# A change to a kernel

A Trainium2 kernel in raw Bass. Each change is traced through the code before it is run; then its result is given, and at the end why.

## The inputs

From the reference program:

~~~python
kernel_name = 'mk_audio_tower_d4_tok_audfeat768_r4_72995f'
~~~

The reference program's inputs, by name, type and shape:

~~~text
x: float32 [32, 125, 192]
L0_tok_gamma: float32 [192]
L0_tok_beta: float32 [192]
L0_tok_w: float32 [192]
L0_tok_b: float32 [1]
L0_attn_proj: float32 [64, 16]
L0_attn_ln1_g: float32 [192]
L0_attn_ln1_b: float32 [192]
L0_attn_ln2_g: float32 [192]
L0_attn_ln2_b: float32 [192]
L0_attn_W1: float32 [192, 768]
L0_attn_b1: float32 [768]
L0_attn_W2: float32 [768, 192]
L0_attn_b2: float32 [192]
L0_ffn_w1: float32 [192, 96]
L0_ffn_b1: float32 [96]
L0_ffn_w2: float32 [96, 8]
L0_ffn_b2: float32 [8]
L0_ffn_down_w: float32 [8, 192, 256]
L0_ffn_down_b: float32 [8, 256]
L0_ffn_up_w: float32 [8, 256, 192]
L0_ffn_gamma: float32 [192]
L0_ffn_beta: float32 [192]
L1_attn_Wq: float32 [192, 192]
L1_attn_bq: float32 [192]
L1_attn_Wk: float32 [192, 192]
L1_attn_bk: float32 [192]
L1_attn_Wv: float32 [192, 192]
L1_attn_bv: float32 [192]
L1_attn_Wo: float32 [192, 192]
L1_attn_bo: float32 [192]
L1_ffn_router_w: float32 [192, 8]
L1_ffn_router_b: float32 [8]
L1_ffn_w1: float32 [8, 192, 512]
L1_ffn_w2: float32 [8, 192, 512]
L1_ffn_w3: float32 [8, 512, 192]
L2_attn_w_qkv: float32 [576, 192]
L2_attn_b_qkv: float32 [576]
L2_attn_w_proj: float32 [192, 192]
L2_attn_b_proj: float32 [192]
L2_attn_sw_qkv: float32 [576]
L2_attn_sw_proj: float32 [192]
L2_attn_s_a1: float32 [1]
L2_attn_s_attn: float32 [1]
L2_attn_s_a2: float32 [1]
L2_attn_s_a3: float32 [1]
L2_ffn_in_weight: float32 [768, 192]
L2_ffn_in_bias: float32 [768]
L2_ffn_out_weight: float32 [768, 192]
L3_attn_ln1_g: float32 [192]
L3_attn_ln1_b: float32 [192]
L3_attn_Wq: float32 [192, 192]
L3_attn_bq: float32 [192]
L3_attn_Wk: float32 [192, 16]
L3_attn_bk: float32 [16]
L3_attn_Wv: float32 [192, 16]
L3_attn_bv: float32 [16]
L3_attn_ln2_g: float32 [192]
L3_attn_ln2_b: float32 [192]
L3_attn_Wg: float32 [192, 8]
L3_attn_bg: float32 [8]
L3_attn_W1: float32 [8, 192, 768]
L3_attn_b1: float32 [8, 768]
L3_attn_W2: float32 [8, 768, 192]
L3_attn_b2: float32 [8, 192]
L3_ffn_gate_w: float32 [8, 192]
L3_ffn_w13: float32 [8, 1024, 192]
L3_ffn_w2: float32 [8, 192, 512]
L3_ffn_norm_w: float32 [8, 192]
~~~

## The kernel

This version passes the check below. Parts that the changes do not touch are left out, as marked.

~~~python
import math
from contextlib import ExitStack
import numpy as np
import concourse.bass as bass
from concourse import mybir
ALU = mybir.AluOpType
ACT = mybir.ActivationFunctionType
AX = mybir.AxisListType
F32 = mybir.dt.float32
BF16 = mybir.dt.bfloat16
I32 = mybir.dt.int32
I16 = mybir.dt.int16
# ... lines 13 to 17 left out
D = 192
TP = 128
KP = 96
HALVES = D // KP
HEADS = 12
# ... lines 23 to 27 left out
TOKENS = NB * NT
FULL = 128
REST = D - FULL
TN = -(-TOKENS // TP)
WIDTH = TN * TP
LAST = TOKENS - (TN - 1) * TP
SLOTS = 2
# ... lines 35 to 38 left out
        self.eng, self.sem, self.base, self.i, self.per, self.k = eng, sem, 0, None, 0, 0
# ... lines 40 to 60 left out
class Kit:
    def __init__(self, nc, dram, ctx):
        self.nc, self.dram, self.ctx, self.count, self.used = nc, dram, ctx, 0, []
# ... lines 64 to 66 left out
    def stage(self, what):
        if len(self.used) > 100:
            self.nc.clear_and_free_semaphores(self.used)
            self.nc.all_engine_barrier()
            self.used = []
        self.count += 1
        self.what = f"{self.count}_{what}_"
        return ExitStack()
    def sb(self, ctx, name, shape, dt=F32):
        return ctx.enter_context(self.nc.sbuf_tensor(getname(self, name), shape, dt))
    def ps(self, ctx, name, shape, dt=F32):
        return ctx.enter_context(self.nc.psum_tensor(getname(self, name), shape, dt))
    def sem(self, ctx, name):
        self.used.append(self.nc.alloc_semaphore(name=getname(self, name)))
        return self.used[-1]
# ... lines 82 to 84 left out
def norm_stage(kit, src, rows, dst=None, dst_t=None, g=None, b=None, rms=False, stats=None, after=(), loads=(), doubled=None):
    nc = kit.nc
    N = src.shape[1]
    with kit.stage("norm") as ctx:
# ... lines 89 to 91 left out
        stage = [kit.sb(ctx, f"stage{u}", [rows, D]) for u in range(SLOTS)]
# ... lines 93 to 95 left out
            kit.sem(ctx, n) for n in ("stats", "chain", "var_ready", "std_ready", "normed", "pe_done",
                                      "evacuated", "taken"))
        block = ctx.enter_context(nc.Block(no_gpsimd_drain=True))
        if after or loads or doubled is not None:
            @block.sync
            def _(sp):
                for arrived, to, of in loads:
                    sp.dma_start(to, of).then_inc(arrived, 16)
                if doubled is not None:
                    for sem, (a, z) in zip(doubled, DOUBLED):
                        sp.wait_ge(evacuated if g is None else taken, z)
                        sp.dma_start(dst_t[REST:FULL, 1, a * TP:z * TP], dst_t[0:REST, 1, a * TP:z * TP]).then_inc(sem, 16)
                for sem, count in after:
                    sp.wait_ge(sem, count)
# ... lines 110 to 200 left out
def doubling(kit, what):
    return [kit.nc.alloc_semaphore(name=f"{what}_doubled{q}") for q in range(len(DOUBLED))]
# ... lines 203 to 205 left out
def to_tiles(rows):
    return [(slice(0, TP), slice(0, TN - 1), rows[0:(TN - 1) * TP].rearrange("(i p) d -> p i d", p=TP)),
            (slice(0, LAST), slice(TN - 1, TN), rows[(TN - 1) * TP:TOKENS].rearrange("(i p) d -> p i d", i=1))]
LOADS = 8
# ... lines 210 to 213 left out
def choose_stage(kit, H, X1, Y, gb, proj):
    nc, dram = kit.nc, kit.dram
    with kit.stage("choose") as ctx:
# ... lines 217 to 233 left out
        loaded, rest_loaded = [kit.sem(ctx, f"loaded{q}") for q in range(LOADS)], kit.sem(ctx, "rest_loaded")
# ... lines 235 to 240 left out
        block = ctx.enter_context(nc.Block(no_gpsimd_drain=True))
# ... lines 242 to 379 left out
def mlp_weights(kit, ctx, what, w1, w2, b1, b2=None):
    sb = lambda n, s: ctx.enter_context(kit.nc.sbuf_tensor(f"{what}_{n}", s, F32))
# ... lines 382 to 388 left out
def mlp_stage(kit, what, XT, w, acc, func, stats, doubled, plus=None):
# ... lines 390 to 395 left out
    with kit.stage(what) as ctx:
# ... lines 397 to 399 left out
        first_done, hidden_done, y_done, added, summed, stats_done = (
            kit.sem(ctx, n) for n in ("first_done", "hidden_done", "y_done", "added", "summed", "stats_done"))
        block = ctx.enter_context(nc.Block(no_gpsimd_drain=True))
# ... lines 403 to 434 left out
        def _(act):
            nc.scalar.preload_act_table(func)
            for g in range(G):
                for m, t in enumerate(ORDER):
                    n = g * HT + m
                    act.wait_ge(first_done, n + 1)
                    if m == 0 and g >= 2:
                        act.wait_ge(y_done, 2 * (g - 1))
                    nc.scalar.activation(hidden[g % 2][:, t, :], first[m][:, 0:GT], func,
                                         bias=w["b1"][:, t:t + 1]).then_inc(hidden_done, 1)
        @block.vector
        def _(dve):
            v = nc.vector
            if plus is not None:
                v.tensor_tensor(acc[:], acc[:], plus[:], ALU.add).then_inc(summed, 1)
                dve.wait_ge(summed, 1)
                v.tensor_tensor(acc[:], acc[:], across(w["b2"][:], 1, TN), ALU.add).then_inc(summed, 1)
                dve.wait_ge(summed, 2)
# ... lines 453 to 458 left out
ROWS = TP
def tiles_for(choices):
    return -(-TOKENS * choices // ROWS) + 7
class Routing:
    def __init__(self, kit, ctx, what, choices, scaled, paired=True):
# ... lines 464 to 466 left out
        self.what, self.choices, self.scaled, self.tiles = what, choices, scaled, tiles_for(choices)
        sb = lambda n, s, dt=F32: ctx.enter_context(nc.sbuf_tensor(f"{what}_routing_{n}", s, dt))
# ... lines 469 to 474 left out
        self.results = nc.dram_tensor(f"{what}_results", (choices * WIDTH + self.tiles * ROWS, D), F32).ap()
def by_partition(rows, a=0, z=TN):
    of = rows.rearrange("(p i) d -> p i d", i=TN)
    cuts = [(slice(0, TP), slice(a, min(z, TN - 1)))] + ([(slice(0, LAST), slice(TN - 1, TN))] if z == TN else [])
    return [(p, i, of[p, i, :]) for p, i in cuts]
def dispatch_stage(kit, route, best=None, coef_of=None, cap=None):
    nc = kit.nc
    E, T, R = 8, route.tiles, route.choices
    NV = 2 if route.scaled else 1
    with kit.stage(route.what + "_dispatch") as ctx:
        before = kit.sb(ctx, "before", [TP, TP])
# ... lines 486 to 515 left out
        block = ctx.enter_context(nc.Block(no_gpsimd_drain=True))
# ... lines 517 to 541 left out
            def _(sp):
                sp.wait_ge(route.saved, 16 * route.saves)
# ... lines 544 to 632 left out
class Experts:
    def __init__(self, kit, ctx, what, w1, w2, gated=False, b1=None, b2=None, nw=None):
        nc = kit.nc
        sb = lambda n, s, dt=F32: ctx.enter_context(nc.sbuf_tensor(f"{what}_experts_{n}", s, dt))
# ... lines 637 to 642 left out
        self.loaded = nc.alloc_semaphore(name=f"{what}_experts_loaded")
        self.loads = 16 * (self.E + (b2 is not None) + (self.b1_cols is not None))
    def pending(self):
        loads = [(self.loaded, self.w2[:, e], self.w2_dram[e].rearrange("(t r) w -> r t w", r=128)) for e in range(self.E)]
        if self.b2 is not None:
            loads.append((self.loaded, self.b2_rows[:].rearrange("p e w -> p (e w)"),
                          self.b2.rearrange("e w -> (e w)").partition_broadcast(TP)))
        if self.b1_cols is not None:
            loads.append((self.loaded, self.b1_cols[:], self.b1))
        return loads
def routed_mlp_stage(kit, what, route, ex, func, low=False, g=None, b=None, ahead=None, beside=None):
    nc = kit.nc
    T, HT, GATES, E = route.tiles, ex.HT, 2 if ex.gated else 1, ex.E
    BANKS = 2 if HT == 2 else -(-HT // 4)
    NX, NY, NW, LAG = 16, 4, 3, 12
# ... lines 658 to 660 left out
    LOADS = (1 if paired else HALVES) + row_b1 + (ex.nw is not None)
    PAIRS = GATES * HT // 2
    with kit.stage(what) as ctx:
# ... lines 664 to 676 left out
        loaded = [kit.sem(ctx, f"loaded{u}") for u in range(NW)]
# ... lines 678 to 680 left out
        block = ctx.enter_context(nc.Block(no_gpsimd_drain=True))
# ... lines 682 to 684 left out
        def _(sp):
            for j in range(T):
# ... lines 687 to 690 left out
                if paired:
                    sp.dma_start(w1[u][:].rearrange("r t w -> r (t w)"), ex.w1[ds(e, 1)]
                                 .rearrange("a r w -> (a r) w")).then_inc(loaded[u], 16)
                for k in range(0 if paired else HALVES):
                    sp.dma_start(w1[u][0:KP, k, :], ex.w1[ds(e, 1), k * KP:(k + 1) * KP, :]
                                 .rearrange("a r w -> (a r) w")).then_inc(loaded[u], 16)
                if row_b1:
                    sp.dma_start(w1[u][KP:KP + 1, 0, :], ex.b1[ds(e, 1), :]).then_inc(loaded[u], 16)
                if ex.nw is not None:
                    sp.dma_start(nw[u][:], ex.nw[ds(e, 1)].rearrange("a r k -> (a r) k")).then_inc(loaded[u], 16)
        @block.gpsimd
        def _(pool):
            for j in range(T + LAG):
# ... lines 704 to 708 left out
                if i >= 0:
                    pool.wait_ge(y_done, i + 1)
                    nc.gpsimd.indirect_dma_start(route.results, to(i), y[i % NY][:], None).then_inc(put[i % NY], 16)
# ... lines 712 to 714 left out
        def _(pe):
# ... lines 716 to 723 left out
            def expand(j):
# ... lines 725 to 733 left out
                for t in range(PAIRS):
                    for a in range(2):
                        rows = slice(a * REST, (a + 1) * REST)
# ... lines 737 to 749 left out
            pe.wait_ge(ex.loaded, ex.loads)
            turn(0)
            for j in range(T):
# ... lines 753 to 756 left out
                pe.wait_ge(loaded[j % NW], 16 * LOADS * (j // NW + 1))
# ... lines 758 to 775 left out
        def _(act):
            nc.scalar.preload_act_table(func)
            for j in range(T + 1):
                if j < T:
# ... lines 780 to 789 left out
                    elif ex.nw is None:
                        rows = slice(0, FULL if paired else KP)
                        nc.scalar.activation(xT[j % 2][rows], turned[j % 2][:, :, 0:ROWS], ACT.Copy).then_inc(xT_ready, 1)
                    else:
                        act.wait_ge(loaded[j % NW], 16 * LOADS * (j // NW + 1))
# ... lines 795 to 818 left out
        def _(dve):
# ... lines 820 to 823 left out
            if ex.b2 is not None:
                assert not route.scaled
                dve.wait_ge(ex.loaded, ex.loads)
# ... lines 827 to 856 left out
def collect_stage(kit, what, route, to, stats):
    nc = kit.nc
    R = route.choices
    with kit.stage(what) as ctx:
        back = [kit.sb(ctx, f"back{r}", [TP, TN, D]) for r in range(R)]
        loaded = [kit.sem(ctx, f"loaded{q}") for q in range(len(PARTS))]
        cleared, added, stats_done = (kit.sem(ctx, n) for n in ("cleared", "added", "stats_done"))
        block = ctx.enter_context(nc.Block(no_gpsimd_drain=True))
        @block.gpsimd
        def _(pool):
            for r in range(R):
                nc.gpsimd.memset(back[r][LAST:TP, TN - 1, :], 0.0).then_inc(cleared, 1)
                pool.wait_ge(cleared, r + 1)
        @block.sync
        def _(sp):
            for q, (a, z) in enumerate(PARTS):
                for r in range(R):
                    for p, i, of in by_partition(route.results[r * WIDTH:(r + 1) * WIDTH], a, z):
                        sp.dma_start(back[r][p, i, :], of).then_inc(loaded[q], 16)
        @block.vector
        def _(dve):
            dve.wait_ge(cleared, R)
            n = 0
            for q, (a, z) in enumerate(PARTS):
                dve.wait_ge(loaded[q], 16 * R * (2 if z == TN else 1))
                at = to[:, a:z, :]
                for r in range(R):
                    n += 1
                    nc.vector.tensor_tensor(at, at, back[r][:, a:z, :], ALU.add).then_inc(added, 1)
                    dve.wait_ge(added, n)
# ... lines 887 to 892 stand in the diff
        loaded, zeroed = kit.sem(ctx, "loaded"), kit.sem(ctx, "zeroed")
        block = ctx.enter_context(nc.Block(no_gpsimd_drain=True))
        @block.sync
        def _(sp):
            for to, of in loads:
                sp.dma_start(to, of).then_inc(loaded, 16)
            sp.wait_ge(loaded, 16 * len(loads))
        @block.gpsimd
        def _(pool):
            for to, value in zeros:
                nc.gpsimd.memset(to, value).then_inc(zeroed, 1)
            if zeros:
                pool.wait_ge(zeroed, len(zeros))
def add_stage(kit, what, to, of):
    nc = kit.nc
    with kit.stage(what) as ctx:
        done = kit.sem(ctx, "done")
        block = ctx.enter_context(nc.Block(no_gpsimd_drain=True))
        @block.vector
        def _(dve):
            nc.vector.tensor_tensor(to, to, of, ALU.add).then_inc(done, 1)
            dve.wait_ge(done, 1)
EXP2_MAGIC = MAGIC + 127.0
def performer_stage(kit, X1, Y, H, rows, X2, stats, vectors, later):
    nc, dram = kit.nc, kit.dram
    M = 64
# ... lines 919 to 923 left out
    with ExitStack() as outer:
        sb = lambda n, s, dt=F32: outer.enter_context(nc.sbuf_tensor(f"perf_{n}", s, dt))
# ... lines 926 to 929 left out
        with kit.stage("performer") as ctx:
# ... lines 931 to 937 left out
            whole = several("whole", [NT, HEADS * M + HEADS], 3, I32)
# ... lines 939 to 953 left out
            names = ("made", "chain", "y_ready", "y_squared", "diag_ready", "proj_ready", "y_turned", "yT_ready", "u_done",
                     "rmax_ready", "shift_ready", "less_ready", "rmax_turned", "kmax_ready", "kmax_spread", "fall_ready",
                     "whole_ready", "rest_ready", "power_ready", "rooted", "once", "twice", "q_ready", "kv_ready",
                     "q_turned", "ctx_done", "qT_ready", "ctx_ready", "out_done", "rden_ready", "out_ready", "added", "kept", "loaded", "stats_done")
            (made, chain, y_ready, y_squared, diag_ready, proj_ready, y_turned, yT_ready, u_done, rmax_ready, shift_ready,
             less_ready, rmax_turned, kmax_ready, kmax_spread, fall_ready, whole_ready, rest_ready, power_ready, rooted,
             once, twice, q_ready, kv_ready, q_turned, ctx_done, qT_ready, ctx_ready, out_done, rden_ready, out_ready,
             added, kept, loaded, stats_done) = (kit.sem(ctx, n) for n in names)
            part = [kit.sem(ctx, f"part{q}") for q in range(NB // PREP)]
            upto = [0] + [min((q + 1) * PREP * NT // TP, TN - 1) for q in range(NB // PREP)]
            block = ctx.enter_context(nc.Block(no_gpsimd_drain=True))
            @block.gpsimd
            def _(pool):
# ... lines 967 to 971 left out
                g.memset(X2[LAST:TP, TN - 1, :], 0.0).then_inc(made, 1)
                pool.wait_ge(made, 4)
                g.memset(H[LAST:TP, TN - 1, :], 0.0).then_inc(made, 1)
# ... lines 975 to 982 left out
            def _(sp):
# ... lines 984 to 986 left out
                for p, i, of in to_tiles(kit.rows):
                    sp.dma_start(H[p, i, :], of).then_inc(loaded, 16)
# ... lines 989 to 998 left out
                sp.dma_start(X2[0:LAST, TN - 1, :], rows[(TN - 1) * TP:TOKENS]).then_inc(loaded, 16)
                sp.wait_ge(loaded, 16 * 3)
# ... lines 1001 to 1079 left out
            def _(act):
# ... lines 1081 to 1095 left out
                def find_whole(b):
# ... lines 1097 to 1099 left out
                    a(whole[b % 3][:], arg[b % 3][:], ACT.Relu, bias=bias[0:NT, 0:1]).then_inc(whole_ready, 1)
# ... lines 1101 to 1138 left out
            def _(dve):
                v = nc.vector
                def prepare(c):
                    rows = slice(c * PREP, (c + 1) * PREP)
# ... lines 1143 to 1164 left out
                def find_rest(b):
# ... lines 1166 to 1169 left out
                    v.tensor_scalar(whole[b % 3][:], whole[b % 3][:], 23, None, ALU.logical_shift_left).then_inc(power_ready, 1)
# ... lines 1171 to 1173 left out
                def raise_q(b):
                    dve.wait_ge(twice, b + 1)
                    dve.wait_ge(power_ready, b + 1)
                    v.tensor_tensor(arg[b % 3][:], arg[b % 3][:], whole[b % 3][:].bitcast(F32), ALU.mult).then_inc(q_ready, 1)
# ... lines 1178 to 1229 left out
                dve.wait_ge(loaded, 16 * 3)
# ... lines 1231 to 1245 left out
        norm_stage(kit, X2, TP, dst_t=XT, g=gb[:, 0, :], b=gb[:, 1, :], stats=stats, after=[arrived], doubled=doubled)
# ... lines 1247 to 1285 left out
def router_stage(kit, what, tokens_t, w, bias, coef, kind, n_experts=8, best=None, picks=None, save=None, meanwhile=None):
    nc = kit.nc
    E = n_experts
    with kit.stage(what) as ctx:
# ... lines 1290 to 1299 left out
        block = ctx.enter_context(nc.Block(no_gpsimd_drain=True))
        logits = p_logits[:, 0:TN * E].rearrange("t (b e) -> t b e", e=E)
        @block.gpsimd
        def _(pool):
            nc.gpsimd.memset(wide[:, :, E:STREAM], 0.0).then_inc(widened, 1)
            for k, ww in enumerate(w):
                nc.gpsimd.tensor_copy(wide[:, k, 0:E], ww).then_inc(widened, 1)
            nc.gpsimd.iota(rank[:], pattern=[[-1, E]], base=E, channel_multiplier=0,
                           allow_small_or_imprecise_dtypes=True).then_inc(made, 1)
# ... lines 1309 to 1311 left out
            def _(sp):
                rows = save[1].rearrange("(p i) d -> p i d", i=TN)
                sp.dma_start(rows[:, :, 0:D], save[0][:]).then_inc(saved, 16)
                sp.dma_start(rows[:, :, D:2 * FULL], save[0][:, :, FULL:D]).then_inc(saved, 16)
                sp.wait_ge(saved, 32)
        @block.tensor
        def _(pe):
            pe.wait_ge(widened, 1 + len(w))
            for b in range(TN):
                for k, x in enumerate(tokens_t):
                    ins = nc.tensor.matmul(p_logits[:, b * E:b * E + STREAM], x[:, b * TP:(b + 1) * TP], wide[:, k, :],
                                           start=(k == 0), stop=(k == len(w) - 1))
            ins.then_inc(logits_done, 1)
        @block.scalar
        def _(act):
            act.wait_ge(shifted, 1)
            nc.scalar.activation(p[:], p[:], ACT.Exp).then_inc(exped, 1)
# ... lines 1329 to 1371 left out
def front_stage(kit, route, H, stats, X1, w, bias, coef, kind, best=None, Z=None, meanwhile=None, after=(), loads=()):
# ... lines 1373 to 1375 left out
    with kit.stage(route.what + "_front") as ctx:
# ... lines 1377 to 1388 left out
        block = ctx.enter_context(nc.Block(no_gpsimd_drain=True))
        logits = p_logits[:, 0:TN * E].rearrange("t (b e) -> t b e", e=E)
        route.saves = 2
        @block.gpsimd
        def _(pool):
            nc.gpsimd.memset(wide[:, :, E:STREAM], 0.0).then_inc(widened, 1)
            pool.wait_ge(*after[0])
            nc.gpsimd.tensor_copy(wide[:, :, 0:E], w[:]).then_inc(widened, 1)
            nc.gpsimd.iota(rank[:], pattern=[[-1, E]], base=E, channel_multiplier=0,
                           allow_small_or_imprecise_dtypes=True).then_inc(made, 1)
# ... lines 1399 to 1524 left out
def l0_ffn(kit, H, stats, X1, l1a):
    nc, dram = kit.nc, kit.dram
    E, R = 8, 96
    with ExitStack() as outer:
        sb = lambda n, s: outer.enter_context(nc.sbuf_tensor("l0f_" + n, s, F32))
        coef = sb("coef", [TP, TN, E])
        route = Routing(kit, outer, "l0f", 2, True)
# ... lines 1532 to 1544 left out
        norm_stage(kit, H, TP, dst=X1, dst_t=XT, stats=stats, after=[arrived, l1a.arrived],
                   loads=loads + l1a.loads + ex.pending())
        with kit.stage("l0f_hidden") as ctx:
# ... lines 1548 to 1553 left out
            block = ctx.enter_context(nc.Block(no_gpsimd_drain=True))
# ... lines 1555 to 1570 left out
            def _(pool):
                pool.wait_ge(maxed, 1)
                nc.gpsimd.partition_all_reduce(l1a.w_max, wide[:], 128, RMAX).then_inc(reduced, 1)
                pool.wait_ge(reduced, 1)
            @block.sync
            def _(sp):
                rows = route.rows.rearrange("(p i) d -> p i d", i=TN)
                sp.dma_start(rows[:, :, 0:D], X1[:]).then_inc(saved, 16)
                sp.dma_start(rows[:, :, D:2 * FULL], X1[:, :, FULL:D]).then_inc(saved, 16)
                sp.wait_ge(saved, 32)
            @block.tensor
            def _(pe):
                for g in range(G):
                    if g >= SLOTS:
                        pe.wait_ge(hidden_done, g - SLOTS + 1)
                    for k in range(HALVES):
                        ins = nc.tensor.matmul(p_h[g % SLOTS][:, 0:W], w1[:, k, :],
                                               XT[:, k, g * W:(g + 1) * W], start=(k == 0), stop=(k == 1))
                    ins.then_inc(product_done, 1)
            @block.scalar
            def _(act):
                for g in range(G):
                    act.wait_ge(product_done, g + 1)
                    nc.scalar.activation(hT[:, g * W:(g + 1) * W], p_h[g % SLOTS][:, 0:W], ACT.Gelu,
                                         bias=rb1[:, 0:1]).then_inc(hidden_done, 1)
                act.wait_ge(hidden_done, G)
        router_stage(kit, "l0f_router", [hT], [w2[:]], rb2[:], coef, "two", picks=route.picks)
        early.close()
        dispatch_stage(kit, route, coef_of=coef)
        routed_mlp_stage(kit, "l0f_mlp", route, ex, ACT.Gelu)
        l0f_tail_stage(kit, route, X1, H, gb, stats, l1a.x_max)
PARTS = ((0, 6), (6, 12), (12, 17), (17, 22))
def l0f_tail_stage(kit, route, X, H, gb, stats, x_max):
    nc = kit.nc
    R = route.choices
    with kit.stage("l0f_tail") as ctx:
        back = [kit.sb(ctx, f"back{r}", [TP, TN, D]) for r in range(R)]
# ... lines 1608 to 1610 left out
        loaded = [kit.sem(ctx, f"loaded{q}") for q in range(len(PARTS))]
# ... lines 1612 to 1614 left out
        block = ctx.enter_context(nc.Block(no_gpsimd_drain=True))
        @block.sync
        def _(sp):
            for q, (a, z) in enumerate(PARTS):
                for r in range(R):
                    for p, i, of in by_partition(route.results[r * WIDTH:(r + 1) * WIDTH], a, z):
                        sp.dma_start(back[r][p, i, :], of).then_inc(loaded[q], 16)
        @block.vector
        def _(dve):
# ... lines 1624 to 1644 left out
            for q, (a, z) in enumerate(PARTS):
                dve.wait_ge(loaded[q], 16 * R * (2 if z == TN else 1))
# ... lines 1647 to 1658 left out
            for q, (a, z) in enumerate(PARTS):
                dve.wait_ge(applied, len(PARTS) + q + 1)
                if z == TN:
                    link(v.memset(X[LAST:TP, TN - 1, :], 0.0))
# ... lines 1663 to 1665 left out
        def _(pool):
            pool.wait_ge(maxed, 1)
            nc.gpsimd.partition_all_reduce(x_max, row_max[:], TP, RMAX).then_inc(reduced, 1)
            pool.wait_ge(reduced, 1)
        @block.scalar
        def _(act):
            a_ = nc.scalar.activation
            nc.scalar.preload_act_table(ACT.Sqrt)
            for u, of in enumerate((X, H)):
# ... lines 1675 to 1677 left out
                for a, z in PARTS:
# ... lines 1679 to 1681 left out
def l1_ffn(kit, H, stats, l2a, l2a_arrived, l2a_loads):
    nc, dram = kit.nc, kit.dram
    E = 8
    with ExitStack() as outer:
        sb = lambda n, s, dt=F32, ctx=outer: ctx.enter_context(nc.sbuf_tensor("l1f_" + n, s, dt))
        route = Routing(kit, outer, "l1f", 1, True)
# ... lines 1688 to 1699 left out
        collect_stage(kit, "l1f_out", route, H, stats)
def l2_ffn(kit, H, stats, w, arrived):
    nc, dram = kit.nc, kit.dram
    with ExitStack() as outer:
        XT = outer.enter_context(nc.sbuf_tensor("l2f_xT", [FULL, HALVES, WIDTH], F32))
        doubled = doubling(kit, "l2f")
        norm_stage(kit, H, TP, dst_t=XT, stats=stats, after=[arrived], doubled=doubled)
        mlp_stage(kit, "l2f_mlp", XT, w, H, ACT.Gelu, stats, doubled)
def l3a_front_stage(kit, route, H, stats, X, Y, vectors, after, loads):
# ... lines 1709 to 1714 left out
    with kit.stage("l3a_front") as ctx:
# ... lines 1716 to 1725 left out
        p_part = [kit.ps(ctx, f"p_part{q}", [TP, 512]) for q in range(len(PARTS))]
# ... lines 1727 to 1732 left out
        block = ctx.enter_context(nc.Block(no_gpsimd_drain=True))
        c_v, c_g, c_s = con[:, 0:DH], con[:, DH:W], con[:, W:W + E]
        c_spread = con[:, W + E:W + E + DH * E].rearrange("p (e j) -> p j e", j=E)
        route.saves = 2
        @block.gpsimd
        def _(pool):
            nc.gpsimd.memset(wide[:, :, W:STREAM], 0.0).then_inc(widened, 1)
            nc.gpsimd.iota(rank[:], pattern=[[-1, E]], base=E, channel_multiplier=0,
                           allow_small_or_imprecise_dtypes=True).then_inc(made, 1)
        @block.sync
        def _(sp):
            for arrived, to, of in loads:
                sp.dma_start(to, of).then_inc(arrived, 16)
            sp.wait_ge(kept, SPLIT)
            sp.wait_ge(kept_too, TN - SPLIT)
            rows = route.rows.rearrange("(p i) d -> p i d", i=TN)
            sp.dma_start(rows[:, :, 0:D], Y[:]).then_inc(route.saved, 16)
            sp.dma_start(rows[:, :, D:2 * FULL], Y[:, :, FULL:D]).then_inc(route.saved, 16)
        @block.tensor
        def _(pe):
# ... lines 1753 to 1765 left out
            for i in range(TN + 2):
# ... lines 1767 to 1777 left out
                if b >= 0:
                    if b == PARTS[q][1]:
                        q += 1
                    at = (b - PARTS[q][0]) * W
# ... lines 1782 to 1817 left out
        def _(dve):
# ... lines 1819 to 1854 left out
            for q, (a, z) in enumerate(PARTS):
# ... lines 1856 to 1882 left out
            link(v.memset(once[LAST:TP, TN - 1, :], 0.0))
# ... lines 1884 to 1887 left out
def l3_attn(kit, H, stats):
    nc, dram = kit.nc, kit.dram
    E = 8
    with ExitStack() as outer:
        sb = lambda n, s, dt=F32: outer.enter_context(nc.sbuf_tensor("l3a_" + n, s, dt))
        X1 = sb("x", [TP, TN, D])
        route = Routing(kit, outer, "l3a", 1, False)
# ... lines 1895 to 1904 left out
            (gb3[:, 0, :], dram["L3_attn_ln2_g_columns"]), (gb3[:, 1, :], dram["L3_attn_ln2_b_columns"]),
            (wv[:], dram["L3_attn_Wv"].rearrange("(k r) w -> r k w", k=HALVES)),
            (bv[:], dram["L3_attn_bv"].partition_broadcast(TP)),
            (wg[:], dram["L3_attn_Wg"].rearrange("(k r) w -> r k w", k=HALVES)),
            (bg[:], dram["L3_attn_bg"].partition_broadcast(TP))])
        l3a_front_stage(kit, route, H, stats, X1, Y, (gb1, gb2, wv, bv, wg, bg), [arrived], loads + ex.pending())
        dispatch_stage(kit, route)
        inner.close()
# ... lines 1913 to 1919 stand in the diff
    with ExitStack() as outer:
        sb = lambda n, s, dt=F32, ctx=outer: ctx.enter_context(nc.sbuf_tensor("l3f_" + n, s, dt))
        route = Routing(kit, outer, "l3f", 2, True)
        ex = Experts(kit, outer, "l3f", dram["L3_ffn_w13"], dram["L3_ffn_w2"], gated=True, nw=dram["L3_ffn_norm_w"])
        X1, coef = sb("x", [TP, TN, D]), sb("coef", [TP, TN, E])
        with ExitStack() as inner:
            Z = sb("z", [TP, TN, D], ctx=inner)
            w = sb("w", [KP, HALVES, E], ctx=inner)
            arrived, loads = pending(kit, "l3f_load", [(w[:], dram["L3_ffn_gate_w"].rearrange("(k r) w -> r k w", k=HALVES))])
            front_stage(kit, route, H, stats, X1, w, None, coef, "capped", Z=Z, after=[arrived], loads=loads + ex.pending())
            dispatch_stage(kit, route, coef_of=coef, cap=cap)
        both = sb("both", [TP, TN])
        routed_mlp_stage(kit, "l3f_mlp", route, ex, ACT.Silu,
# ... lines 1933 to 1939 stand in the diff
HW = HH * NT
NTE = NT + 1
BW = HN * NT
def global_max_stage(kit, what, parts, out):
    nc = kit.nc
    with kit.stage(what) as ctx:
        R = out.shape[0]
        m = kit.sb(ctx, "m", [R, len(parts)])
        one_more = kit.sb(ctx, "one_more", [R, len(parts)])
        zeroed, chain, maxed, reduced = (kit.sem(ctx, n) for n in ("zeroed", "chain", "maxed", "reduced"))
        block = ctx.enter_context(nc.Block(no_gpsimd_drain=True))
        @block.vector
        def _(dve):
            link = Chain(dve, chain)
            link(nc.vector.memset(m[:], 0.0))
            for j, part in enumerate(parts):
                rows = part.shape[0]
                dims = {2: AX.X, 3: AX.XY, 4: AX.XYZ}[len(part.shape)]
                link(nc.vector.tensor_reduce(m[0:rows, j:j + 1], part, dims, ALU.max, apply_absolute_value=True))
            nc.vector.tensor_copy(one_more[:], m[:]).then_inc(maxed, 1)
        @block.gpsimd
        def _(pool):
            pool.wait_ge(maxed, 1)
            nc.gpsimd.partition_all_reduce(out, one_more[:], R, RMAX).then_inc(reduced, 1)
            pool.wait_ge(reduced, 1)
def quantise_turn_stage(kit, what, src, mult, dst_t, clip=None):
# ... lines 1966 to 1968 left out
    with kit.stage(what) as ctx:
# ... lines 1970 to 1972 left out
        block = ctx.enter_context(nc.Block(no_gpsimd_drain=True))
# ... lines 1974 to 1986 left out
        def _(pe):
            for g in range(N // GROUP):
                pe.wait_ge(staged, g + 1)
                if g >= 2:
                    pe.wait_ge(evacuated, g - 1)
                for n in range(GROUP):
                    for k in range(HALVES):
                        ins = nc.tensor.transpose(turned[g % 2][:, k, n * EVEN_ROWS:n * EVEN_ROWS + rows],
                                                  slot[g % 2][:, n, k * KP:(k + 1) * KP], kit.identb[0:rows, 0:rows])
                ins.then_inc(pe_done, 1)
        @block.scalar
        def _(act):
            for g in range(N // GROUP):
                act.wait_ge(pe_done, g + 1)
                w = GROUP * rows
                out = dst_t[:, :, g * w:(g + 1) * w].rearrange("p k (n t) -> p k n t", n=GROUP)
                of = turned[g % 2][:, :, 0:GROUP * EVEN_ROWS].rearrange("p k (n t) -> p k n t", n=GROUP)
                nc.scalar.activation(out, of[:, :, :, 0:rows], ACT.Copy).then_inc(evacuated, 1)
# ... lines 2005 to 2014 left out
UW = CHUNKS * NT
# ... lines 2016 to 2048 left out
def spread_heads(sp, to, Q_v, unit, filled):
    for h in range(HH):
        rows = slice(h * DH, (h + 1) * DH)
# ... lines 2052 to 2058 left out
        self.of = [ctx.enter_context(nc.sbuf_tensor(f"{what}_blocks{u}", [KP, 4, PAD], BF16)) for u in range(2)]
# ... lines 2060 to 2071 left out
def pla_stage(kit, QK, P, scale, recip, heads, VI, VB):
    nc = kit.nc
    M, C, A = pla_lines()
# ... lines 2075 to 2078 left out
    with kit.stage("pla") as ctx:
# ... lines 2080 to 2093 left out
        names = ("made", "scores_done", "top_found", "top_ready", "taken", "less_ready", "count_ready", "fall_ready",
                 "v_ready", "mid_ready", "high_ready", "low_ready", "mid_cut", "high_cut", "line_done", "f_ready",
                 "threes_ready", "fives_summed", "summed", "total_ready", "recip_ready", "stored", "cleared")
        (made, scores_done, top_found, top_ready, taken, less_ready, count_ready, fall_ready, v_ready, mid_ready,
         high_ready, low_ready, mid_cut, high_cut, line_done, f_ready, threes_ready, fives_summed, summed, total_ready,
         recip_ready, stored, cleared) = (kit.sem(ctx, n) for n in names)
        v_set = kit.sem(ctx, "v_set")
        block = ctx.enter_context(nc.Block(no_gpsimd_drain=True))
        K_v = QK[:, 1].rearrange("p k (b t) -> p k b t", t=NT)
        @block.gpsimd
        def _(pool):
            for k, value in enumerate((c[8], c[9] - c[8], c[10] - c[9], A[8] / STEP + 0.5)):
                nc.gpsimd.memset(bias[:, k:k + 1], float(value)).then_inc(made, 1)
        @block.sync
        def _(sp):
            for j in range(1, UNITS):
                if j >= 2:
                    sp.wait_ge(scores_done, j - 1)
                heads.spread(sp, j)
# ... lines 2113 to 2141 left out
        def _(act):
# ... lines 2143 to 2147 left out
            def share_out(j):
# ... lines 2149 to 2151 left out
                ins.then_inc(stored, 1)
# ... lines 2153 to 2174 left out
            act.wait_ge(stored, UNITS)
            act.wait_ge(v_set, NB // 8)
        @block.vector
        def _(dve):
# ... lines 2179 to 2211 left out
            def scale_line(j):
# ... lines 2213 to 2215 left out
                if j >= 2:
                    dve.wait_ge(stored, j - 1)
# ... lines 2218 to 2220 left out
            def sum_up(j):
# ... lines 2222 to 2231 left out
                v.tensor_reduce(total[:], fives[:], AX.X, ALU.add).then_inc(summed, 1)
                dve.wait_ge(summed, j + 1)
# ... lines 2234 to 2250 left out
def packed_context_stage(kit, what, P, VB, out, mult):
    nc = kit.nc
    with kit.stage(what) as ctx:
        whole = [kit.sb(ctx, f"whole{u}", [128, UW], I16) for u in range(2)]
# ... lines 2255 to 2258 left out
        rounded, staged, pe_turned, wT_ready, summed, stored = (
            kit.sem(ctx, n) for n in ("rounded", "staged", "pe_turned", "wT_ready", "summed", "stored"))
        block = ctx.enter_context(nc.Block(no_gpsimd_drain=True))
        @block.vector
        def _(dve):
            for j in range(UNITS + 2):
                u = j % 2
                if j < UNITS:
# ... lines 2267 to 2271 left out
                    nc.vector.tensor_copy(w[u][:], whole[u][:]).then_inc(staged, 1)
                i = j - 2
                if i >= 0:
                    dve.wait_ge(summed, i + 1)
                    nc.vector.tensor_copy(out[:, 2 * i:2 * i + 2, :], p_out[i % 2][:, :, 0:D]).then_inc(stored, 1)
        @block.scalar
        def _(act):
            for j in range(UNITS):
                u = j % 2
                act.wait_ge(pe_turned, j + 1)
                if j >= 2:
                    act.wait_ge(summed, j - 1)
# ... lines 2284 to 2289 left out
        def _(pe):
            for j in range(UNITS + 1):
# ... lines 2292 to 2297 left out
                if i >= 0:
                    pe.wait_ge(wT_ready, i + 1)
                    if i >= 2:
                        pe.wait_ge(stored, i - 1)
                    weigh_values(nc, p_out[i % 2], wT[i % 2], VB, i, wide=True).then_inc(summed, 1)
# ... lines 2303 to 2318 left out
        sb = lambda n, s, dt=F32, ctx=outer: ctx.enter_context(nc.sbuf_tensor("l1a_" + n, s, dt))
# ... lines 2320 to 2330 left out
        sb = lambda n, s, dt=F32: ctx.enter_context(nc.sbuf_tensor("l1a_" + n, s, dt))
# ... lines 2332 to 2339 left out
def l1a_turn_stage(kit, X, l1a):
# ... lines 2341 to 2343 left out
    with kit.stage("l1a_turn") as ctx:
# ... lines 2345 to 2349 left out
        block = ctx.enter_context(nc.Block(no_gpsimd_drain=True))
# ... lines 2351 to 2388 left out
        def _(act):
            for g, (a, z) in enumerate(GROUPS):
                act.wait_ge(turned_done, g + 1)
                nc.scalar.activation(XQT[:, :, a * TP:z * TP], turned[g % 4][:, :, 0:(z - a) * TP], ACT.Copy).then_inc(evacuated, 1)
def l1_attn(kit, H, stats, l1a, early):
    nc, dram = kit.nc, kit.dram
    Q, K, V, O = range(4)
# ... lines 2396 to 2398 left out
    with ExitStack() as outer:
        def sb(n, s, dt=F32, ctx=outer):
            return ctx.enter_context(nc.sbuf_tensor("l1a_" + n, s, dt))
        with ExitStack() as inner:
# ... lines 2403 to 2406 left out
            with kit.stage("l1a_quantise") as ctx:
# ... lines 2408 to 2410 left out
                block = ctx.enter_context(nc.Block(no_gpsimd_drain=True))
# ... lines 2412 to 2414 left out
                def _(pool):
                    heads.clear()
                @block.sync
                def _(sp):
                    sp.wait_ge(heads.made, 2)
                    sp.wait_ge(q_ready, 1)
                    heads.spread(sp, 0)
# ... lines 2422 to 2443 left out
                def _(act):
                    act.wait_ge(qkv_scaled, 1)
                    for a, z in PIECES:
                        nc.scalar.activation(QI[:, :, a:z], QK[:, 0, :, a:z], ACT.Copy,
                                             scale=sc[0:KP, 14:15]).then_inc(q_int, 1)
                    nc.scalar.activation(VI[:, 0:CUT, :], VF[:, 0:CUT, :], ACT.Copy, scale=sc[0:NT, 16:17]).then_inc(v_int, 1)
# ... lines 2450 to 2459 left out
            def _(dve):
                link, v = Chain(dve, chain), nc.vector
                link(v.tensor_scalar(recip[:], recip[:], C_LAST, MAGIC, ALU.mult, ALU.add))
                link(v.tensor_scalar(recip[:], recip[:], -MAGIC, 2.0 ** 15 - 1, ALU.add, ALU.min))
# ... lines 2464 to 2468 left out
            def _(dve):
                link, v = Chain(dve, chain), nc.vector
                link(v.tensor_scalar(p_max[:], p_max[:], 2.0 ** -15 / QMAX, 1e-8, ALU.mult, ALU.max))
                link(v.reciprocal(s_p[:], p_max[:]))
                link(v.tensor_scalar(s_p[:], s_p[:], 2.0 ** -15, None, ALU.mult))
                link(v.tensor_scalar(sc[:, 21:22], p_max[:], sc[:, 18:19], None, ALU.mult))
# ... lines 2475 to 2505 left out
                def _(pe):
                    for i in range(TN):
                        if i >= 4:
                            pe.wait_ge(added, i - 3)
                        n = TP if i < TN - 1 else LAST
                        for k in range(HALVES):
                            ins = nc.tensor.matmul(p_o[i % 4][0:n, 0:D], CT[:, k, i * TP:i * TP + n], W[:, O, k, :],
                                                   start=(k == 0), stop=(k == 1))
                        ins.then_inc(projected, 1)
# ... lines 2515 to 2537 left out
def linear_stage(kit, what, XQT, W, QK, VF, s_xw, qb_col, v_row, qkv_max):
    nc = kit.nc
    with kit.stage(what) as ctx:
# ... lines 2541 to 2545 left out
        block = ctx.enter_context(nc.Block(no_gpsimd_drain=True))
# ... lines 2547 to 2568 left out
        def _(act):
            for g in range(NG):
                for j in range(2):
                    for o in range(HALVES):
                        n = j * HALVES + o
                        act.wait_ge(qk_done, g * 4 + n + 1)
                        nc.scalar.activation(QK[:, j, o, g * GT:(g + 1) * GT], p_qk[n][:, 0:GT], ACT.Identity,
                                             bias=qb_col[:, j, o:o + 1], scale=s_xw[0:KP, j:j + 1]).then_inc(qk_used, 1)
# ... lines 2577 to 2597 left out
        def _(pool):
            pool.wait_ge(maxed, 1)
            nc.gpsimd.partition_all_reduce(qkv_max, row_max[:], 128, RMAX).then_inc(reduced, 1)
            pool.wait_ge(reduced, 1)
def log_int_stage(kit, QK, VB, out, con, heads):
# ... lines 2603 to 2607 left out
    with kit.stage("log_int") as ctx:
# ... lines 2609 to 2624 left out
        (made, cleared, scores_done, raw_ready, top_found, top_rounded, top_cut, top_ready, less_ready,
         xs_ready, quo_ready, power_ready, rem_ready, squared, z_ready, e_ready, summed, total_ready, logged,
         guess_ready, near_ready, newton_done, ratio_ready, rounded, scaled, out_ready, turned_done,
         wT_ready, weighed, stored) = (kit.sem(ctx, n) for n in names)
        block = ctx.enter_context(nc.Block(no_gpsimd_drain=True))
        K_v = QK[:, 1].rearrange("p k (b t) -> p k b t", t=NT)
        @block.gpsimd
        def _(pool):
            for k, value in enumerate((MAGIC, 157 * 2.0 ** 23, 1e-18)):
                nc.gpsimd.memset(bias[:, k:k + 1], value).then_inc(made, 1)
        @block.sync
        def _(sp):
            for j in range(2, U):
                sp.wait_ge(scores_done, j - 1)
                heads.spread(sp, j)
        @block.tensor
        def _(pe):
# ... lines 2642 to 2649 left out
            for j in range(U + 2):
# ... lines 2651 to 2653 left out
                if m >= 0:
                    pe.wait_ge(wT_ready, m + 1)
                    if m >= 1:
                        pe.wait_ge(stored, m)
# ... lines 2658 to 2718 left out
        def _(dve):
# ... lines 2720 to 2763 left out
            def sum_up(j):
                dve.wait_ge(e_ready, j + 1)
                v.tensor_reduce(total[:], by_chunk(e[:]), AX.X, ALU.add).then_inc(summed, 1)
                dve.wait_ge(summed, j + 1)
                v.tensor_scalar(total[:], total[:], 1.0, -1.0, ALU.max, ALU.mult).then_inc(total_ready, 1)
            def store(j):
                dve.wait_ge(weighed, j + 1)
                v.tensor_scalar(out[:, 2 * j:2 * j + 2, :], p_out[:, :, 0:D], to_int, MAGIC, ALU.mult, ALU.add).then_inc(stored, 1)
# ... lines 2772 to 2774 left out
            for j in range(U + 3):
                if 0 <= j - 3:
                    store(j - 3)
# ... lines 2778 to 2843 left out
def l2_attn(kit, H, stats, early, loads):
    nc, dram = kit.nc, kit.dram
    W3 = 3 * D
    with ExitStack() as outer:
        def sb(n, s, dt=F32, ctx=outer):
            return ctx.enter_context(nc.sbuf_tensor("l2a_" + n, s, dt))
        wq, wp, sw, rows, cols, v_row, s4, con, WP = early[0:9]
        QKB = sb("qkb", [KP, 2, HALVES, TOKENS], BF16)
        VB = sb("vb", [NT, NB, D], BF16)
        heads = HeadBlocks(kit, outer, "l2a", QKB)
        with ExitStack() as inner:
            XT = sb("xT", [KP, HALVES, WIDTH], F32, inner)
            norm_stage(kit, H, TP, dst_t=XT, stats=stats, loads=loads)
            with kit.stage("l2a_qkv") as ctx:
# ... lines 2858 to 2864 left out
                block = ctx.enter_context(nc.Block(no_gpsimd_drain=True))
                @block.gpsimd
                def _(pool):
                    heads.clear()
                @block.sync
                def _(sp):
                    sp.wait_ge(heads.made, 2)
                    sp.wait_ge(qk_used, 8)
                    for j in range(2):
                        heads.spread(sp, j)
                X_g = XT[:, :, 0:TOKENS].rearrange("p k (g n) -> p k g n", n=GT)
# ... lines 2876 to 2896 left out
                def _(act):
                    act.sem_inc(qk_scaled, 4)
                    with act.Fori(0, NG) as g:
                        for n in range(4):
                            act.wait_ge(qk_done, g * 4 + n + 1)
                            act.wait_ge(qk_used, g * 4 + n + 1)
                            nc.scalar.activation(t_qk[n][:], p_qk[n][:, 0:GT], ACT.Identity, bias=cols[:, n:n + 1],
                                                 scale=con[0:KP, 7:8]).then_inc(qk_scaled, 1)
# ... lines 2905 to 2925 left out
        with ExitStack() as last:
            CT = sb("cT", [KP, HALVES, TOKENS], BF16, last)
            quantise_turn_stage(kit, "l2a_cq", CX, None, CT, clip=(-128.0, 127.0))
            O = sb("out", [TP, TN, D], F32, last)
            with kit.stage("l2a_project") as ctx:
                p_o = [kit.ps(ctx, f"p_o{u}", [TP, 512]) for u in range(4)]
                chain, cleared, projected, stored, biased, rounded, stats_done = (
                    kit.sem(ctx, n) for n in ("chain", "cleared", "projected", "stored", "biased", "rounded", "stats_done"))
                whole = O[:].bitcast(I32)
                THIRDS = ((0, 8), (8, 16), (16, TN))
                block = ctx.enter_context(nc.Block(no_gpsimd_drain=True))
                @block.gpsimd
                def _(pool):
                    nc.gpsimd.memset(O[LAST:TP, TN - 1, :], 0.0).then_inc(cleared, 1)
                @block.tensor
                def _(pe):
                    for i in range(TN):
                        if i >= 4:
                            pe.wait_ge(stored, i - 3)
                        n = TP if i < TN - 1 else LAST
                        for k in range(HALVES):
                            ins = nc.tensor.matmul(p_o[i % 4][0:n, 0:D], CT[:, k, i * TP:i * TP + n], WP[:, k, :],
                                                   start=(k == 0), stop=(k == 1))
                        ins.then_inc(projected, 1)
                @block.vector
                def _(dve):
                    link, v = Chain(dve, chain), nc.vector
                    dve.wait_ge(cleared, 1)
                    def finish(q):
                        a, z = THIRDS[q]
                        dve.wait_ge(rounded, q + 1)
                        link(v.tensor_scalar(O[:, a:z, :], whole[:, a:z, :], -128.0, 127.0, ALU.max, ALU.min))
# ... lines 2958 to 2960 left out
                    for q, (a, z) in enumerate(THIRDS):
                        for i in range(a, z):
                            dve.wait_ge(projected, i + 1)
                            n = TP if i < TN - 1 else LAST
                            v.tensor_tensor(O[0:n, i, :], p_o[i % 4][0:n, 0:D], rows[0:n, 0, :], ALU.mult).then_inc(stored, 1)
                        dve.wait_ge(stored, z)
# ... lines 2967 to 2972 left out
                def _(act):
                    for q, (a, z) in enumerate(THIRDS):
                        act.wait_ge(biased, q + 1)
                        nc.scalar.activation(whole[:, a:z, :], O[:, a:z, :], ACT.Copy, scale=con[:, 9:10]).then_inc(rounded, 1)
def build(nc, dram, out):
    with ExitStack() as ctx:
        kit = Kit(nc, dram, ctx)
        sb = lambda n, s, c: c.enter_context(nc.sbuf_tensor(n, s, F32))
        H = kit.sb(ctx, "H", [TP, TN, D])
        stats = kit.sb(ctx, "stats", [TP, TN, 6])
        kit.rows = nc.dram_tensor("tokens_rows", (TOKENS, D), F32).ap()
        kit.saved = nc.alloc_semaphore(name="tokens_saved"), 16 * NB
        kit.arrived = nc.alloc_semaphore(name="performer_arrived")
# ... lines 2986 to 3000 left out
        with ExitStack() as second:
# ... lines 3002 to 3008 left out
            arrived, l2a_loads = pending(kit, "l2a_load", [
# ... lines 3010 to 3015 left out
                (v_row[:], dram["L2_attn_b_qkv"][2 * D:W3].partition_broadcast(KP))] +
                [(s4[:, j:j + 1], dram[f"L2_attn_{n}"].partition_broadcast(128))
                 for j, n in enumerate(("s_a1", "s_attn", "s_a2", "s_a3"))])
            l1_ffn(kit, H, stats, l2a, arrived, l2a_loads)
            with ExitStack() as third:
                w, loads = mlp_weights(kit, third, "l2f", dram["L2_ffn_in_weight"], dram["L2_ffn_out_weight"],
                                       dram["L2_ffn_in_bias"])
                mlp_arrived, loads = pending(kit, "l2f_load", loads)
# ... lines 3024 to 3038 stand in the diff
    nc = bacc.Bacc("TRN2", target_bir_lowering=False, num_devices=1)
    arrays, dram = {}, {}
    for name, array in host_layout(inputs).items():
        arrays[f"in_{name}_dram"] = array
        dram[name] = nc.dram_tensor(f"in_{name}_dram", array.shape, mybir.dt.from_np(array.dtype),
                                    kind="ExternalInput").ap()
    out = nc.dram_tensor("out_0_dram", (NB, NT, D), F32, kind="ExternalOutput").ap()
    build(nc, dram, out)
    result = run_bass_kernel_spmd(nc, [arrays], core_ids=[0])
    return result.results[0]["out_0_dram"]
~~~

## The check

Each version is built for the chip and then run in the instruction-level simulator with its race detector on. The run must end, and the outputs must be finite and agree with the reference within bounds. A version can fail by a data race, a semaphore race, a deadlock, NaN or inf, wrong values, a read of memory that it has not written, or a refusal by the build. The simulator fills memory that was never written with NaN and refuses most reads of bytes that still belong to an earlier tile.

## Change 1, to the kernel above

~~~diff
--- before.py
+++ after.py
@@ -887,6 +887,41 @@
                 for i in range(a, z):
                     nc.vector.bn_stats(stats[:, i, :], to[:, i, :]).then_inc(stats_done, 1)
             dve.wait_ge(stats_done, TN)
+def deliver_stage(kit, what, route, H, out):
+    nc = kit.nc
+    R = route.choices
+    of_out = out.rearrange("b t d -> (b t) d")
+    with kit.stage(what) as ctx:
+        back = [kit.sb(ctx, f"back{r}", [TP, TN, D]) for r in range(R)]
+        loaded = [kit.sem(ctx, f"loaded{q}") for q in range(len(PARTS))]
+        summed, stored = kit.sem(ctx, "summed"), kit.sem(ctx, "stored")
+        block = ctx.enter_context(nc.Block(no_gpsimd_drain=True))
+        @block.sync
+        def _(sp):
+            for q, (a, z) in enumerate(PARTS):
+                for r in range(R):
+                    for p, i, of in by_partition(route.results[r * WIDTH:(r + 1) * WIDTH], a, z):
+                        sp.dma_start(back[r][p, i, :], of).then_inc(loaded[q], 16)
+        @block.scalar
+        def _(act):
+            whole = of_out[0:(TN - 1) * TP].rearrange("(i p) d -> p i d", p=TP)
+            for q, (a, z) in enumerate(PARTS):
+                act.wait_ge(summed, R * q + (2 * R if z == TN else R))
+                act.dma_start(whole[:, a:min(z, TN - 1), :], H[:, a:min(z, TN - 1), :]).then_inc(stored, 16)
+            act.dma_start(of_out[(TN - 1) * TP:TOKENS].rearrange("(i p) d -> p i d", i=1),
+                          H[0:LAST, TN - 1:TN, :]).then_inc(stored, 16)
+            act.wait_ge(stored, 16 * (len(PARTS) + 1))
+        @block.vector
+        def _(dve):
+            n = 0
+            for q, (a, z) in enumerate(PARTS):
+                dve.wait_ge(loaded[q], 16 * R * (2 if z == TN else 1))
+                for r in range(R):
+                    for p, i in ((slice(0, TP), slice(a, min(z, TN - 1))),) + (
+                            ((slice(0, LAST), slice(TN - 1, TN)),) if z == TN else ()):
+                        nc.vector.tensor_tensor(H[p, i, :], H[p, i, :], back[r][p, i, :], ALU.add).then_inc(summed, 1)
+                        n += 1
+                    dve.wait_ge(summed, n)
 def load_stage(kit, what, loads, zeros=()):
     nc = kit.nc
     with kit.stage(what) as ctx:
@@ -1913,7 +1948,7 @@
         routed_mlp_stage(kit, "l3a_mlp", route, ex, ACT.Gelu, g=gb3[:, 0, :], b=gb3[:, 1, :],
                          beside=lambda link, v, i: link(v.tensor_tensor(H[:, i, :], H[:, i, :], X1[:, i, :], ALU.add)))
         collect_stage(kit, "l3a_out", route, H, stats)
-def l3_ffn(kit, H, stats):
+def l3_ffn(kit, H, stats, out):
     nc, dram = kit.nc, kit.dram
     E = 8
     cap = -(-5 * 2 * TOKENS // (4 * E))
@@ -1933,7 +1968,7 @@
                          ahead=lambda link, v: link(v.tensor_reduce(both[:], coef[:], AX.X, ALU.add)),
                          beside=lambda link, v, i: link(v.scalar_tensor_tensor(
                              H[:, i, :], X1[:, i, :], both[:, i:i + 1], H[:, i, :], ALU.mult, ALU.add)))
-        collect_stage(kit, "l3f_out", route, H, stats)
+        deliver_stage(kit, "l3f_out", route, H, out)
 QMAX = 127.0
 HH = HEADS // 2
 HN = 3
@@ -3024,15 +3059,7 @@
                 l2_attn(kit, H, stats, l2a, loads)
                 l2_ffn(kit, H, stats, w, mlp_arrived)
         l3_attn(kit, H, stats)
-        l3_ffn(kit, H, stats)
-        with kit.stage("store") as stage:
-            stored = kit.sem(stage, "stored")
-            block = stage.enter_context(nc.Block(no_gpsimd_drain=True))
-            @block.sync
-            def _(sp):
-                for p, i, of in to_tiles(out.rearrange("b t d -> (b t) d")):
-                    sp.dma_start(of, H[p, i, :]).then_inc(stored, 16)
-                sp.wait_ge(stored, 32)
+        l3_ffn(kit, H, stats, out)
 def kernel(**inputs):
     import concourse.bacc as bacc
     from concourse.bass_utils import run_bass_kernel_spmd
~~~

### Trace

1. The hunks in order, without judgement.
- Hunk 1 adds `deliver_stage(kit, what, route, H, out)`. It has SBUF tensors `back{r}` of [TP, TN, D], semaphores `loaded{q}`, `summed` and `stored`, and SP, ACT and DVE programs. It reads `route.results`, updates `H` and writes `out`.
- Hunk 2 gives `l3_ffn` the parameter `out`.
- Hunk 3 replaces `collect_stage(kit, "l3f_out", route, H, stats)` with `deliver_stage(..., H, out)`.
- Hunk 4 removes the `store` stage (semaphore `stored`, two SP DMAs through `to_tiles`, `sp.wait_ge(stored, 32)`) and passes `out` to `l3_ffn`.

2. Constants. `PARTS = ((0, 6), (6, 12), (12, 17), (17, 22))`, and `collect_stage` tests `z == TN` on them, so TN = 22, TP = 128 and WIDTH = 2816. LAST = TOKENS - 2688. The route is `Routing(kit, outer, "l3f", 2, True)`, so R = 2.

3. SP loads. `by_partition` returns one cut for q = 0, 1, 2 and two for q = 3: (0:128, 17:21) and (0:LAST, 21:22). Each cut is one DMA for each r. The totals are 32, 32, 32 and 64. The DVE waits `16 * R * (2 if z == TN else 1)`, which is 32, 32, 32 and 64. Every wait is for the complete total of its own semaphore. The Trainium skill's DMA page warns that two DMAs sharing one semaphore can satisfy a partial count early; no partial count is awaited here.

4. DVE loop by hand.
- q = 0: r = 0 adds `back[0][0:128, 0:6]` into `H[0:128, 0:6]`, n = 1, wait 1. Then r = 1, n = 2, wait 2.
- q = 1 gives n = 3, 4, and q = 2 gives n = 5, 6.
- q = 3, r = 0: the instruction on tiles 17:21 gives n = 7 and the one on (0:LAST, 21:22) gives n = 8, then wait 8. For r = 1, n = 9 and 10, then wait 10.

Does r = 1 read H before r = 0 has landed? `dve.wait_ge(summed, n)` stands outside the inner loop but inside the r loop, so both pieces of r = 0 are complete. The two pieces of one r are not separated by a wait, but they touch tiles 17..20 and tile 21, which share no bytes. This closes.

5. ACT waits. The threshold is `R * q + (2 * R if z == TN else R)`: 2, 4, 6, and then 6 + 4 = 10. Step 4 gives 2, 4, 6 and 10 at the ends of the parts. Could a count be reached by a different increment? Only the DVE increments `summed`. Each r is fully awaited before the next begins, and the Trainium skill's PSUM page states that the VectorE queue is strict FIFO. The count 2 can therefore only mean both adds of part 0, and the others follow in the same way. The increments sit on the adds themselves, so they fire on completion.

6. Does an ACT DMA read H bytes that the DVE still writes? The DMA of q = 0 reads `H[:, 0:6, :]` while the DVE may be writing tiles 6:12, which are disjoint. The DMA of q = 2 reads 12:17 while q = 3 writes 17:22. The DMA of q = 3 reads 17:21 after count 10, and the final DMA reads `H[0:LAST, 21:22, :]` after the same wait on that queue. No later add returns to an earlier part. No overlap remains.

7. Completion of the stores. There are four part DMAs and one tail DMA, so 5 * 16 = 80. The wait is `16 * (len(PARTS) + 1)` = 80. It is the only wait on `stored` and takes the full total, so the mixed completion order of the five DMAs does not matter. The output has landed before ACT leaves the block. This also stands in for the removed `sp.wait_ge(stored, 32)`.

8. Output addresses. The removed store used `to_tiles`: token i*128 + p from `H[p, i]` for i < 21, and `(i p) d -> p i d` with i=1 for the tail. The new `whole` is the same view of rows 0:2688, sliced as 0:6, 6:12, 12:17 and 17:21. These cover tiles 0..20 once each. The tail is [LAST, 1, D] on both sides, since the slice `TN - 1:TN` keeps the dimension. No destination element is named twice, and every token row is written.

Is the mix with the `(p i)` order of `route.results` wrong? `collect_stage` also adds `back[r]` loaded through `by_partition` to `to[:, a:z, :]`. There, results row p*22 + i belongs to the token held at `[p, i]`. The new loads use the same function, base `r * WIDTH` and destination, so the correspondence is kept.

9. Padding. The memset of `back[r][LAST:TP, TN - 1, :]` is gone together with `dve.wait_ge(cleared, R)`. Is that memory read? DVE reads of tile 21 use `slice(0, LAST)`, and the wide piece stops at `min(z, TN - 1)` = 21, so it never reaches tile 21. The DMAs read tile 21 only in 0:LAST. The unwritten bytes have no reader.

10. Lost `bn_stats`. Does anything still need `stats` after `l3f_out`? `l3_ffn` was the last computing call in `build`, followed only by the store, which read `H`. Nothing reads `stats` afterwards.

11. Legality of operands. Each `tensor_tensor` has two fp32 SBUF inputs starting at partition 0, so both are in one quadrant and the hang described for differing quadrants does not arise. The ACT DMAs go from SBUF to DRAM with equal fp32 dtype, neither transpose nor cast. The Trainium skill's DMA page allows plain DMAs issued from ACT on HWDGE. The SBUF side takes its partitions from dim 0, with tile steps inside the row. Descriptors are 768-byte runs: 128*6 rows over 16 engines is 48 each, far below 65,535. If LAST gives few engines, the tail is at most 128 rows.

12. Entry and neighbours. `H` was last changed inside `routed_mlp_stage` by `beside`, and `route.results` by the indirect DMAs counted in `put`. Those final waits are in left-out lines, but `collect_stage` started with the same SP reads of results and DVE reads of H at the same place. The new ACT accesses to H come only after DVE counts. `back` keeps its names and shape, so the space equals that of the stage replaced. Names `back0`, `loaded0` and so on go through `getname` under a fresh `kit.stage` counter.

13. Semaphores and names. The new stage allocates 4 + 2 = 6 where the old one took 4 + 3 and the store one more. `kit.stage` clears `used` only at entry, before the new allocations, so no live semaphore is lost. `PARTS` and `by_partition` are module names resolved at the call. `l3_ffn` has one visible caller, which was updated, and `out` is a parameter of `build`. SP waits for nothing in the new block, but the DVE waits for all its loads, so no DMA is still in flight at the block's end. The wait chain runs SP to DVE to ACT without a back edge, so there is no cycle.

14. Weighing. Counts agree on all three chains (32/32/32/64, 2/4/6/10, 80), addresses cover the output once, and the dropped memset and statistics have no readers. The riskiest new access is the ACT DMA reading `H[:, a:min(z, TN - 1), :]` while the DVE works on the next part. It is closed by `act.wait_ge(summed, R * q + (2 * R if z == TN else R))` together with the disjoint tiles. The forecast is that the version passes.

Verdict before the run: it passes the check (chance of passing: 95 in 100).

### Result

The version passed the check. It also gave the right result on a Trainium2 chip.

## Why change 1 passed

A near version deadlocked:

~~~text
DeadlockException: Deadlock detected!
simulate(): machine quiescent with 5 timeline(s) still parked — deadlock:
  The program has branches, so an instruction said to be still to come may never run.
  Core 0: ACT is stuck at I-33704 (DMACopy, kernel.py:910): 41_l3f_out_summed (Sem156) is 10 and must be >= 16. Everything found on this core that adds to it has run; DVE I-33729 (TensorTensor, kernel.py:922) is the last in program order.
  Core 0: PL is stuck at I-33746 (EventSemaphore): barrier_Pool_Activation_PE_DVE_SP_gather (Sem96) is 3 and must be >= 4. ACT I-33738 (EventSemaphore, just after kernel.py:911) would add 1, but comes 4 instructions after I-33704, where ACT is stuck.
[cut]
~~~

From that version to this one:

~~~diff
--- before.py
+++ after.py
@@ -907,5 +907,5 @@
             whole = of_out[0:(TN - 1) * TP].rearrange("(i p) d -> p i d", p=TP)
             for q, (a, z) in enumerate(PARTS):
-                act.wait_ge(summed, 2 * R * q + (2 * R if z == TN else R))
+                act.wait_ge(summed, R * q + (2 * R if z == TN else R))
                 act.dma_start(whole[:, a:min(z, TN - 1), :], H[:, a:min(z, TN - 1), :]).then_inc(stored, 16)
             act.dma_start(of_out[(TN - 1) * TP:TOKENS].rearrange("(i p) d -> p i d", i=1),
~~~

The version could most easily have broken at the ACT wait, whose threshold must match the increments the DVE makes.

Each (part, r) pair adds one to `summed` for the wide cut. The part with `z == TN` adds a second for `(slice(0, LAST), slice(TN - 1, TN))`. With R = 2 the counts at the ends of the parts are 2, 4, 6 and 10. `R * q + (2 * R if z == TN else R)` gives exactly these.

The near version used `2 * R * q`, which gives 2, 6, 10 and 16. The second and third stores would merely have come late. The fourth asks for 16 when only 10 increments exist. The message says so: `summed` "is 10 and must be >= 16", and the DVE's TensorTensor that is last in program order has already run. ACT never reaches the closing barrier, so Pool waits there at 3 of 4.

The rule, from the code and the message, is that a wait's threshold must not exceed the increments that will be made. That it must also not fall below the running total at the end of its part comes from the code. There the increments sit on the adds themselves, so each count means completed adds, and later parts touch other tiles of `H`. A threshold set too low was not run.

The trace in hindsight. The forecast was right. Steps 4 and 5 decided it: they count 2, 4, 6 and 10 increments and match them with the ACT thresholds, the expression the near version had wrong.

The other totals recount correctly: loads 32, 32, 32 and 64; stores 5 * 16 = 80.

Step 12 rested on left-out lines for the end of `routed_mlp_stage` and leaned on `collect_stage` having started with the same reads. It also relied on `getname`, which is not printed. The passing run settles both for the checker, and the correct result on the chip shows no harm there. It also settles the dropped memset of step 9.

To carry over. When a store is moved to another engine and waits on a running count, list the increments the producer makes per part, including a last part with an extra cut. Then compare each threshold with that running total, the last one above all.
